# A change to a kernel

A Trainium2 kernel in raw Bass for eight cores. Each change is traced through the code before it is run; then its result is given, and at the end why.

## The inputs

From the reference program:

~~~python
kernel_name = 'mk_prb_d1_jaxref_2048_8f03e5'
def setup_inputs(seed: int = 0):
    np.random.seed(seed)
    _w = jnp.asarray
    def _L0_attn_setup():
        import jax, jax.numpy as jnp
        import numpy as np
        N_HEADS = 16
        D_HEAD = 128
        D_MODEL = 2048
        MAXLEN = 2048
        key = jax.random.key(seed)
        ks = jax.random.split(key, 9)
        b, t = (2, 2048)
        hd = N_HEADS * D_HEAD
        init = 0.02
        return {'x': jax.random.normal(ks[0], (b, t, D_MODEL), dtype=jnp.float32), 'Wq': jax.random.normal(ks[1], (D_MODEL, hd), dtype=jnp.float32) * init, 'bq': jnp.zeros((hd,), dtype=jnp.float32), 'Wk': jax.random.normal(ks[2], (D_MODEL, hd), dtype=jnp.float32) * init, 'bk': jnp.zeros((hd,), dtype=jnp.float32), 'Wv': jax.random.normal(ks[3], (D_MODEL, hd), dtype=jnp.float32) * init, 'bv': jnp.zeros((hd,), dtype=jnp.float32), 'Wo': jax.random.normal(ks[4], (hd, D_MODEL), dtype=jnp.float32) * init, 'bo': jnp.zeros((D_MODEL,), dtype=jnp.float32)}
    _L0_attn_in = _L0_attn_setup()
    def _L0_ffn_setup():
        import jax, jax.numpy as jnp
        import numpy as np
        GROUP_SIZE = 64
        def ternary_quant(w_fp32, g=GROUP_SIZE):
            w = w_fp32.astype(jnp.bfloat16)
            w_g = w.reshape(-1, g)
            scale = jnp.clip(jnp.mean(jnp.abs(w_g), axis=-1, keepdims=True), 1e-08, None)
            q = jnp.clip(jnp.round(w_g / scale), -1, 1)
            w_hat = (q * scale).reshape(w.shape)
            return w + jax.lax.stop_gradient(w_hat - w)
        def rms_norm(x):
            eps = jnp.finfo(x.dtype).eps.astype(jnp.float32)
            xf = x.astype(jnp.float32)
            inv = jax.lax.rsqrt(jnp.mean(xf * xf, axis=-1, keepdims=True) + eps)
            return (xf * inv).astype(x.dtype)
        key = jax.random.key(seed)
        k1, k2, k3 = jax.random.split(key, 3)
        B, S, D = (2, 2048, 2048)
        H = 4 * D
        x = jax.random.normal(k1, (B, S, D), dtype=jnp.float32).astype(jnp.bfloat16)
        w_gate_up = jax.random.normal(k2, (2 * H, D), dtype=jnp.float32) * 0.02
        w_proj = jax.random.normal(k3, (D, H), dtype=jnp.float32) * 0.02
        return {'x': x, 'w_gate_up': w_gate_up, 'w_proj': w_proj}
    _L0_ffn_in = _L0_ffn_setup()
    _d = {
        "L0_attn_x": _L0_attn_in["x"],
        "L0_attn_Wq": _L0_attn_in["Wq"],
        "L0_attn_bq": _L0_attn_in["bq"],
        "L0_attn_Wk": _L0_attn_in["Wk"],
        "L0_attn_bk": _L0_attn_in["bk"],
        "L0_attn_Wv": _L0_attn_in["Wv"],
        "L0_attn_bv": _L0_attn_in["bv"],
        "L0_attn_Wo": _L0_attn_in["Wo"],
        "L0_attn_bo": _L0_attn_in["bo"],
        "L0_ffn_w_gate_up": _L0_ffn_in["w_gate_up"],
        "L0_ffn_w_proj": _L0_ffn_in["w_proj"],
    }
    _x0 = _d["L0_attn_x"]
    _d["L0_attn_x"] = jax.random.normal(jax.random.fold_in(jax.random.key(seed), 1), (4, 2048, 2048), dtype=_x0.dtype)
    del _x0
    return _d
~~~

## The kernel

This version passes the check below. Parts that the changes do not touch are left out, as marked.

~~~python
import numpy as np
import ml_dtypes
import concourse.bass as bass
import concourse.mybir as mybir
from concourse.bass_utils import run_bass_kernel_spmd
BF = ml_dtypes.bfloat16
F32 = mybir.dt.float32
BF16 = mybir.dt.bfloat16
U32 = mybir.dt.uint32
AF = mybir.ActivationFunctionType
AL = mybir.AluOpType
AX = mybir.AxisListType
T = 2048
TQ = 1024
D = 2048
NH = 16
NC_ = 16
FFH = 8192
EPS_LN = 1e-5
EPS_RMS = float(np.finfo(np.float32).eps)
SCL = float(1.0 / np.float32(np.sqrt(np.float64(128))))
BIG = 1.0e30
NGU = 64
NDN = 32
NPR = NGU + NDN
# ... lines 26 to 29 left out
def pieces(i):
    n = 256 * (i + 1)
    return [n] if i < 4 else [1024, n - 1024]
# ... lines 33 to 49 left out
UNITS, FILLS = proj_units()
UNIT_AT = {u: n for n, u in enumerate(UNITS)}
def head_items(h):
    n = len(FILLS[h][1])
    return [x for x in (HEAD8 if n > 4 else HEAD4) if x[0] != "F" or x[1] < n]
def build_nc():
    nc = bass.Bass("TRN2", target_bir_lowering=False, dynamic_dma_scratch_size=8192)
    def din(name, shape, dt=F32):
        return nc.dram_tensor(name, shape, dt, kind="ExternalInput").ap()
    x_d = din("x_p", [16, 128, D])
    xt_d = din("x_t", [16, 128, TQ])
    wq_d = din("wq_p", [16, 128, D])
    wk_d = din("wk_p", [16, 128, D])
    wv_d = din("wv_p", [4, 128, 16 * 512])
    wo_d = din("wo_p", [16, 128, D])
    wf_d = din("wf_p", [NPR, 128, 4096])
    bias_d = din("bias_p", [128, 64])
    mask_d = din("mask_p", [128, 256])
    on4_d = din("on4", [128, 128], BF16)
    out_d = nc.dram_tensor("out", [16, 128, TQ], F32, kind="ExternalOutput").ap()
    acc_d = nc.dram_tensor("accd", [16, 128, TQ], F32, kind="Internal").ap()
    SB = nc.SBUF_PARTITION_SIZE_BYTES
    BASE = 8192 + 512
    KB = 1024
    def at(name, cols, dt, o):
        n = cols * (2 if dt == BF16 else 4)
        assert o >= BASE and o + n <= SB, (name, o, n)
        return nc.alloc_sbuf_tensor_at(name, [128, cols], dt, offset=o)
    o = BASE
    bias = at("bias", 64, F32, o); o += 256
    mask = at("mask", 256, F32, o); o += KB
    on4 = at("on4s", 128, BF16, o); o += 256
    onf = at("onf", 128, F32, o); o += 512
    bqs = at("bqs", 16, F32, o); o += 64
    st = [at("st%d" % i, 24, F32, o + 128 * i) for i in range(2)]; o += 256
    sm = [at("sm%d" % i, 8, F32, o + 32 * i) for i in range(4)]; o += 128
    C2 = o
    silu = [at("silu%d" % i, 512, F32, o + 2 * KB * i) for i in range(2)]; o += 4 * KB
    hsq = at("hsq", 512, F32, o); o += 2 * KB
    acc = at("acc", 1024, F32, o); o += 4 * KB
    gs = at("gs", 256, F32, o); o += KB
    ghi = at("ghi", 256, BF16, o); o += 512
    glo = at("glo", 256, BF16, o); o += 512
    sc = [at("sc%d" % i, 256, BF16, o + 512 * i) for i in range(2)]; o += KB
    RW = o
    w = [at("w%d" % i, 4096, BF16, RW + 8 * KB * i) for i in range(4)]
    a2 = at("a2", 4096, BF16, RW + 32 * KB)
    XO = RW + 40 * KB
    XT = [at("XT_own", 16 * TQ, BF16, XO)]
    HO = XO + 32 * KB
    assert HO + 128 * KB <= SB, (HO, SB)
    Hb = at("Hb", 64 * TQ, BF16, HO)
    V = [at("V%d" % i, 16 * 512, BF16, HO + 16 * KB * i) for i in range(2)]
    PTB = at("PTB", 16 * 512, BF16, HO + 32 * KB)
    WvB = at("WvB", 16 * 512, BF16, HO + 32 * KB)
    WvA = at("WvA", 16 * 512, BF16, HO + 48 * KB)
    XT.append(at("XT_oth", 16 * TQ, BF16, HO + 64 * KB))
    Qb = at("Qb", 16 * TQ, BF16, HO + 96 * KB)
    Xf = [at("Xf%d" % i, D, F32, HO + 96 * KB + 8 * KB * i) for i in range(3)]
    XN = [at("XN%d" % i, D, BF16, HO + 120 * KB + 4 * KB * i) for i in range(2)]
    KT = [at("KT%d" % i, T, BF16, C2 + 4 * KB * i) for i in range(2)]
    Ss = [at("Ss%d" % i, T, F32, RW + 8 * KB * i) for i in range(2)]
    Pb = [at("Pb%d" % i, T, BF16, RW + 16 * KB + 4 * KB * i) for i in range(2)]
    Wk = [at("Wk%d" % i, D, BF16, RW + 24 * KB + 4 * KB * i) for i in range(2)]
    PTA = at("PTA", 8 * 512, BF16, RW + 32 * KB)
    Wq = [at("Wq%d" % i, D, BF16, RW + 4 * KB * i) for i in range(6)]
    Wo = [at("Wo%d" % i, D, BF16, HO + 64 * KB + 4 * KB * i) for i in range(3)]
    xr = [at("xr%d" % i, TQ, F32, HO + 76 * KB + 4 * KB * i) for i in range(2)]
    ev = [at("ev%d" % i, TQ, F32, HO + 84 * KB + 4 * KB * i) for i in range(2)]
    inv = at("inv", TQ, F32, XO)
    act_ = [at("act%d" % i, TQ, F32, XO + 4 * KB * (1 + i)) for i in range(3)]
    ost = [at("ost%d" % i, TQ, F32, XO + 4 * KB * (4 + i)) for i in range(3)]
    PS = nc.alloc_psum_tensor("PS", [128, 4096], F32)
    def bank(n, lo=0, hi=512):
        return PS[:, n * 512 + lo:n * 512 + hi]
    names = ["cst", "misc", "dve", "x_ld0", "x_ld1", "x_ld2", "ln_var", "ln_std", "xn_done",
             "xt_st0", "xt_st1", "pu_mm", "pu_ev", "s_mm", "s_ev", "ex_done", "p_done",
             "pt_st0", "pt_st1", "pv_mm", "o_ev", "om_mm", "om_ev", "g_mm", "red", "hi_done",
             "lo_done", "sc_done", "abs_done", "qt_done", "pr_mm", "gu_mm", "silu_done", "h_done",
             "sq_done", "acc_done", "rms_mm", "rms_std", "inv_done", "dn_mm", "dn_ev",
             "wk_ld0", "wk_ld1", "wv2_ld", "wv3_ld"]
    names += ["wvA_ld%d" % i for i in range(4)] + ["wvB_ld%d" % i for i in range(4)]
    names += ["wq_ld%d" % i for i in range(6)] + ["wo_ld%d" % i for i in range(3)]
    names += ["xr_ld0", "xr_ld1", "ev_st0", "ev_st1"] + ["w_ld%d" % i for i in range(4)]
    names += ["ac_ld%d" % i for i in range(3)] + ["out_st%d" % i for i in range(3)]
    S = {n: nc.alloc_semaphore(n) for n in names}
    def w_stat(j, u, c):
        k = (u * 16 + c) * 128
        return w[j % 4][:, k:k + 128]
# ... lines 139 to 187 left out
    def pe_pv(e, h, half):
        g = h // 4
        n = 4 * h + 2 * (half + 1)
        e.wait_ge(S["pu_ev"], UNIT_AT[("V", g, 15)] + 1)
        e.wait_ge(S["pt_st0"], 16 * n)
        e.wait_ge(S["pt_st1"], 16 * n)
        if h:
            e.wait_ge(S["o_ev"], 2 * h - 1 + half)
        last = 7 if half == 0 else 15
        pt = PTB if half else PTA
        for j in range(last + 1):
            i0 = max(0, j // 2 - 4 * half)
            ii = e.matmul(bank(6 + half, i0 * 128, 512),
                          V[g % 2][:, j * 512 + (h % 4) * 128:j * 512 + (h % 4) * 128 + 128],
                          pt[:, j * 512 + i0 * 128:(j + 1) * 512],
                          start=(j == 0), stop=(j == last))
        ii.then_inc(S["pv_mm"], 1)
    def pe_gsum(e, j):
        e.wait_ge(S["hi_done"], j + 1)
        if j >= 2:
            e.wait_ge(S["sc_done"], j - 1)
        e.matmul(bank(6 + j % 2, 0, 256), on4[:, :], ghi[:, :], start=True, stop=False)
        e.wait_ge(S["lo_done"], j + 1)
        e.matmul(bank(6 + j % 2, 0, 256), on4[:, :], glo[:, :], start=False,
                 stop=True).then_inc(S["g_mm"], 1)
    def pe_oproj(e, dd, half, h0, h1):
        for h in range(h0, h1):
            ii = e.matmul(bank(2 * (dd % 3) + half), Wo[dd % 3][:, h * 128:(h + 1) * 128],
                          Qb[:, h * TQ + half * 512:h * TQ + half * 512 + 512],
                          start=(h == 0), stop=(h == 15))
        return ii
    def pe_prog(e):
        for n in range(FILLS[0][0]):
            pe_unit(e, n)
        for h in range(NH):
            for kind, i in head_items(h):
# ... lines 224 to 229 left out
                elif h:
                    pe_pv(e, h - 1, 1)
        e.wait_ge(S["o_ev"], 30)
        e.wait_ge(S["pu_ev"], len(UNITS))
        for dd in (2, 0, 1):
# ... lines 235 to 239 left out
        pe_pv(e, 15, 1)
        e.wait_ge(S["o_ev"], 32)
        for dd in range(16):
            if dd >= 3:
                e.wait_ge(S["wo_ld%d" % (dd % 3)], 16 * (dd // 3 + 1))
                e.wait_ge(S["om_ev"], 2 * (dd - 3) + 2)
            for half in range(2):
                pe_oproj(e, dd, half, 15 if dd < 3 else 0, 16).then_inc(S["om_mm"], 1)
            if dd == 8:
                pe_gsum(e, 0)
            if dd == 13:
                pe_gsum(e, 1)
        for j in range(NGU):
            e.wait_ge(S["qt_done"], j + 1)
            for half in range(2):
                n = 2 * j + half
                bk = 2 * ((n + 1) % 3)
                if n < 3:
                    e.wait_ge(S["om_ev"], 2 * 16 - 4 + 2 * n if n < 2 else 32)
                else:
                    e.wait_ge(S["h_done"], n - 2)
                for u in range(2):
                    for c in range(16):
                        k = c * TQ + half * 512
                        ii = e.matmul(bank(bk + u), w_stat(j, u, c), XT[0][:, k:k + 512],
                                      start=(c == 0), stop=(c == 15))
                ii.then_inc(S["gu_mm"], 1)
                if half == 0:
                    pe_gsum(e, j + 2)
        for dd in range(16):
            bk = 2 * ((dd + 2) % 3)
            if dd == 0:
                e.wait_ge(S["h_done"], 2 * NGU)
            elif dd >= 3:
                e.wait_ge(S["dn_ev"], 2 * (dd - 3) + 2)
            for q in range(2):
                j = NGU + 2 * dd + q
                e.wait_ge(S["qt_done"], j + 1)
                for u in range(2):
                    for c in range(16):
                        k = ((2 * q + u) * 16 + c)
                        for half in range(2):
                            ii = e.matmul(bank(bk + half), w_stat(j, u, c),
                                          Hb[:, k * TQ + half * 512:k * TQ + half * 512 + 512],
                                          start=(k == 0), stop=(k == 63))
                    if u == 0 and j + 2 < NPR:
                        pe_gsum(e, j + 2)
                ii.then_inc(S["dn_mm"], 1)
                if dd == 0 and q == 0:
                    e.wait_ge(S["acc_done"], 2 * NGU + 1)
                    for half in range(2):
                        ii = e.matmul(bank(2 * ((dd + 3) % 3) + half), onf[:, :],
                                      acc[:, half * 512:(half + 1) * 512], start=True, stop=True)
                    ii.then_inc(S["rms_mm"], 1)
                if dd == 0 and q == 1:
                    e.wait_ge(S["inv_done"], 1)
    def act_unit(e, n):
        kind, a, b = UNITS[n]
        bk = 4 + n % 2
        e.wait_ge(S["pu_mm"], n + 1)
        if kind == "V":
            if a >= 2 and b == 0:
                e.wait_ge(S["pv_mm"], 8 * (a - 1))
            ii = e.activation(V[a % 2][:, b * 512:(b + 1) * 512], bank(bk), AF.Copy)
        elif kind == "Q":
            dst = Qb[:, :].rearrange("p (h i c r) -> p h i c r", h=16, i=8, c=16)[:, b::2, :, a, :]
            src = bank(bk).rearrange("p (k r i) -> p k i r", k=8, r=8)
            ii = e.activation(dst, src, AF.Identity, bias=bqs[:, a:a + 1], scale=-SCL)
        else:
            dst = KT[a % 2][:, :].rearrange("p (k s x) -> p k s x", s=2, x=128)
            dst = dst[:, 4 * (b % 2):4 * (b % 2) + 4, b // 2, :]
            src = bank(bk).rearrange("p (k x) -> p k x", x=128)
            ii = e.activation(dst, src, AF.Identity, bias=bias[:, 16 + a:17 + a])
        ii.then_inc(S["pu_ev"], 1)
    def act_std(e, b):
        e.wait_ge(S["ln_var"], b + 1)
        e.activation(sm[b % 2][:, 3:4], sm[b % 2][:, 2:3], AF.Sqrt).then_inc(S["ln_std"], 1)
    def act_exp(e, n):
        h, i = n // 8, n % 8
        nk = 256 * (i + 1)
        e.wait_ge(S["s_ev"], 12 * h + PIECE0[i + 1])
        e.activation(Ss[n % 2][:, 0:nk], Ss[n % 2][:, 0:nk], AF.Exp, bias=sm[n % 2][:, 4:5],
                     scale=-1.0, accum_out=sm[n % 2][:, 5:6]).then_inc(S["ex_done"], 1)
    def act_o(e, h, half):
        e.wait_ge(S["pv_mm"], 2 * h + half + 1)
        e.activation(Qb[:, h * TQ + half * 512:h * TQ + half * 512 + 512], bank(6 + half),
                     AF.Identity, bias=bias[:, 32 + h:33 + h]).then_inc(S["o_ev"], 1)
    def act_abs(e, j):
        e.wait_ge(S["w_ld%d" % (j % 4)], 16 * (j // 4 + 1))
        if j:
            e.wait_ge(S["qt_done"], j)
        e.activation(a2[:, :], w[j % 4][:, :], AF.Abs, scale=2.0).then_inc(S["abs_done"], 1)
    def act_hi(e, j):
        e.wait_ge(S["red"], j + 1)
        if j:
            e.wait_ge(S["g_mm"], j)
        e.activation(ghi[:, :], gs[:, :], AF.Copy).then_inc(S["hi_done"], 1)
    def act_silu(e, n):
        bk = 2 * ((n + 1) % 3)
        e.wait_ge(S["gu_mm"], n + 1)
        if n >= 2:
            e.wait_ge(S["h_done"], n - 1)
        e.activation(silu[n % 2][:, :], bank(bk), AF.Silu).then_inc(S["silu_done"], 1)
    def act_sq(e, n):
        j, half = n // 2, n % 2
        e.wait_ge(S["h_done"], n + 1)
        if n:
            e.wait_ge(S["acc_done"], n + 1)
        e.activation(hsq[:, :], Hb[:, j * TQ + half * 512:j * TQ + half * 512 + 512],
                     AF.Square).then_inc(S["sq_done"], 1)
    def act_prog(e):
        e.wait_ge(S["cst"], 48)
        e.activation(bqs[:, :], bias[:, 0:16], AF.Copy, scale=-SCL).then_inc(S["misc"], 1)
        e.wait_ge(S["misc"], 1)
        for b in range(4):
            act_std(e, b)
        for b in range(16):
            act_unit(e, 2 * b)
            act_unit(e, 2 * b + 1)
            if b + 4 < 16:
                act_std(e, b + 4)
        for n in range(32, FILLS[0][0]):
            act_unit(e, n)
        for h in range(NH):
            for kind, i in head_items(h):
                if kind == "S":
                    act_exp(e, 8 * h + i)
                elif kind == "F":
                    act_unit(e, FILLS[h][0] + i)
                elif kind == "A":
                    act_o(e, h, 0)
                elif h:
                    act_o(e, h - 1, 1)
        act_o(e, 15, 1)
        act_abs(e, 0)
        act_hi(e, 0)
        act_abs(e, 1)
        act_hi(e, 1)
        for j in range(NGU):
            if j:
                act_silu(e, 2 * j - 1)
            act_hi(e, j + 2)
            if j:
                act_sq(e, 2 * j - 1)
            act_silu(e, 2 * j)
            act_abs(e, j + 2)
            act_sq(e, 2 * j)
        act_silu(e, 2 * NGU - 1)
        act_hi(e, NGU + 2)
        act_sq(e, 2 * NGU - 1)
        act_abs(e, NGU + 2)
        e.wait_ge(S["rms_mm"], 1)
        e.wait_ge(S["dve"], dve_at["eps"])
        for half in range(2):
            ii = e.activation(inv[:, half * 512:(half + 1) * 512], bank(half), AF.Sqrt,
                              bias=sm[2][:, 0:1], scale=1.0 / FFH)
        ii.then_inc(S["rms_std"], 1)
        for j in range(NGU + 3, NPR):
            act_hi(e, j)
            act_abs(e, j)
    chain = [0]
    dve_at = {}
    def own(e, ii):
        ii.then_inc(S["dve"], 1)
        chain[0] += 1
        e.wait_ge(S["dve"], chain[0])
    def dve_ln(e, b):
        xf, s, m = Xf[b % 3], st[b % 2], sm[b % 2]
        e.wait_ge(S["x_ld%d" % (b % 3)], 16 * (b // 3 + 1))
        for k in range(4):
            ii = e.bn_stats(s[:, 6 * k:6 * k + 6], xf[:, k * 512:(k + 1) * 512])
        own(e, ii)
        if b >= 2:
            e.wait_ge(S["xn_done"], b - 1)
        own(e, e.bn_aggr(m[:, 0:2], s[:, :]))
        e.tensor_scalar(m[:, 2:3], m[:, 1:2], EPS_LN, None, AL.add).then_inc(S["ln_var"], 1)
        e.wait_ge(S["ln_std"], b + 1)
        own(e, e.reciprocal(m[:, 6:7], m[:, 3:4]))
        if b >= 2:
            e.wait_ge(S["xt_st%d" % (b % 2)], 16 * (b // 2))
        e.tensor_scalar(XN[b % 2][:, :], xf[:, :], m[:, 0:1], m[:, 6:7], AL.subtract,
                        AL.mult).then_inc(S["xn_done"], 1)
    def dve_evict(e, n):
        h, i = n // 8, n % 8
        s, m = Ss[n % 2], sm[n % 2]
        nk = 256 * (i + 1)
        ps = pieces(i)
# ... lines 427 to 431 left out
        for k, c in enumerate(ps):
# ... lines 433 to 443 left out
            if lastp:
                own(e, ii)
                e.tensor_scalar(s[:, nk - 256:nk], s[:, nk - 256:nk], 1.0, start, AL.mult,
                                AL.min, accum_out=m[:, 4:5]).then_inc(S["s_ev"], 1)
            else:
                ii.then_inc(S["s_ev"], 1)
                e.wait_ge(S["s_ev"], p0 + k + 1)
            col += c
    def dve_norm(e, n):
        nk = 256 * (n % 8 + 1)
        m = sm[n % 2]
        e.wait_ge(S["ex_done"], n + 1)
        own(e, e.reciprocal(m[:, 3:4], m[:, 5:6]))
        if n >= 2:
            e.wait_ge(S["pt_st%d" % (n % 2)], 16 * (n // 2))
        e.tensor_scalar(Pb[n % 2][:, 0:nk], Ss[n % 2][:, 0:nk], m[:, 3:4], None,
                        AL.mult).then_inc(S["p_done"], 1)
    def dve_red(e, j):
        e.wait_ge(S["w_ld%d" % (j % 4)], 16 * (j // 4 + 1))
        if j:
            e.wait_ge(S["lo_done"], j)
            e.wait_ge(S["hi_done"], j)
        e.tensor_reduce(gs[:, :].rearrange("p (u m) -> p u m", u=2),
                        w[j % 4][:, :].rearrange("p (u c m) -> p u m c", u=2, c=16),
                        AX.X, AL.add, apply_absolute_value=True).then_inc(S["red"], 1)
    def dve_scale(e, j):
        e.wait_ge(S["g_mm"], j + 1)
        if j >= 2:
            e.wait_ge(S["qt_done"], j - 1)
        e.tensor_scalar(sc[j % 2][:, :], bank(6 + j % 2, 0, 256), 1.0 / 64, 1e-8, AL.mult,
                        AL.max).then_inc(S["sc_done"], 1)
    def dve_quant(e, j):
        e.wait_ge(S["sc_done"], j + 1)
        e.wait_ge(S["abs_done"], j + 1)
        a4 = a2[:, :].rearrange("p (u c m) -> p u c m", u=2, c=16)
        s4 = sc[j % 2][:, :].rearrange("p (u m) -> p u m", u=2).unsqueeze(2).broadcast_to(
            [128, 2, 16, 128])
        e.tensor_tensor(a4, a4, s4, AL.is_gt)
        for u in range(2):
            w3 = w[j % 4][:, u * 2048:(u + 1) * 2048].bitcast(U32).rearrange(
                "p (c m) -> p c m", c=16)
            s3 = sc[j % 2][:, u * 128:(u + 1) * 128].bitcast(U32).unsqueeze(1).broadcast_to([128, 16, 64])
            ii = e.scalar_tensor_tensor(w3, w3, 0x80008000, s3, AL.bitwise_and, AL.bitwise_or)
        own(e, ii)
        e.tensor_tensor(w[j % 4][:, :], w[j % 4][:, :], a2[:, :], AL.mult).then_inc(
            S["qt_done"], 1)
    def dve_h(e, n):
        j, half = n // 2, n % 2
        bk = 2 * ((n + 1) % 3)
        e.wait_ge(S["silu_done"], n + 1)
        if n == 16:
            e.wait_ge(S["ev_st0"], 16 * 8)
            e.wait_ge(S["ev_st1"], 16 * 8)
        e.tensor_tensor(Hb[:, j * TQ + half * 512:j * TQ + half * 512 + 512], silu[n % 2][:, :],
                        bank(bk + 1), AL.mult).then_inc(S["h_done"], 1)
    def dve_acc(e, n):
        half = n % 2
        e.wait_ge(S["sq_done"], n + 1)
        e.wait_ge(S["acc_done"], max(n, 1))
        a = acc[:, half * 512:(half + 1) * 512]
        e.tensor_tensor(a, a, hsq[:, :], AL.add).then_inc(S["acc_done"], 1)
    def dve_om(e, dd):
        for half in range(2):
            hs = slice(half * 512, (half + 1) * 512)
            e.wait_ge(S["om_mm"], 2 * dd + half + 1)
            if half == 0:
                e.wait_ge(S["xr_ld%d" % (dd % 2)], 16 * (dd // 2 + 1))
                if dd >= 2:
                    e.wait_ge(S["ev_st%d" % (dd % 2)], 16 * (dd // 2))
            e.scalar_tensor_tensor(ev[dd % 2][:, hs], bank(2 * (dd % 3) + half),
                                   bias[:, 48 + dd:49 + dd], xr[dd % 2][:, hs],
                                   AL.add, AL.add).then_inc(S["om_ev"], 1)
    def dve_out(e, dd):
        for half in range(2):
            hs = slice(half * 512, (half + 1) * 512)
            if half == 0:
                e.wait_ge(S["dn_mm"], 2 * dd + 2)
                e.wait_ge(S["inv_done"], 1)
                e.wait_ge(S["ac_ld%d" % (dd % 3)], 16 * (dd // 3 + 1))
                if dd >= 3:
                    e.wait_ge(S["out_st%d" % (dd % 3)], 16 * (dd // 3))
            own(e, e.tensor_tensor(ost[dd % 3][:, hs], bank(2 * ((dd + 2) % 3) + half), inv[:, hs],
                                   AL.mult))
            e.tensor_tensor(ost[dd % 3][:, hs], ost[dd % 3][:, hs], act_[dd % 3][:, hs],
                            AL.add).then_inc(S["dn_ev"], 1)
    def dve_prog(e):
        e.memset(onf[:, :], 1.0)
        own(e, e.memset(sm[2][:, 0:1], EPS_RMS))
        dve_at["eps"] = chain[0]
        e.wait_ge(S["cst"], 48)
        for b in range(16):
            dve_ln(e, b)
        for h in range(NH):
            for kind, i in head_items(h):
                if kind == "S":
                    n = 8 * h + i
                    dve_evict(e, n)
                    if n:
                        dve_norm(e, n - 1)
        dve_norm(e, 127)
        for dd in range(16):
            dve_om(e, dd)
            if dd == 4:
                e.memset(acc[:, :], 0.0).then_inc(S["acc_done"], 1)
                dve_red(e, 0)
            if dd == 8:
                dve_scale(e, 0)
                dve_quant(e, 0)
            if dd == 10:
                dve_red(e, 1)
            if dd == 13:
                dve_scale(e, 1)
        for j in range(NPR):
            if j + 2 < NPR:
                dve_red(e, j + 2)
            if 0 < j <= NGU:
                dve_h(e, 2 * j - 1)
            if j + 1 < NPR:
                dve_quant(e, j + 1)
            if 0 < j <= NGU:
                dve_acc(e, 2 * j - 1)
            if j + 2 < NPR:
                dve_scale(e, j + 2)
            if j < NGU:
                dve_h(e, 2 * j)
                dve_acc(e, 2 * j)
            if j == NGU:
                e.wait_ge(S["rms_std"], 1)
                e.reciprocal(inv[:, :], inv[:, :]).then_inc(S["inv_done"], 1)
            if j > NGU and (j - NGU) % 2 == 0:
                dve_out(e, (j - NGU) // 2 - 1)
        dve_out(e, 15)
    def pool_wk(e, h):
        if h >= 2:
            e.wait_ge(S["pu_mm"], UNIT_AT[("K", h - 2, 3)] + 1)
        e.dma_start(out=Wk[h % 2][:, :], in_=wk_d[h]).then_inc(S["wk_ld%d" % (h % 2)], 16)
    def pool_w(e, j):
        if j >= 4:
            e.wait_ge(S["gu_mm"] if j - 4 < NGU else S["dn_mm"],
                      2 * (j - 4) + 2 if j - 4 < NGU else j - 4 - NGU + 1)
        e.dma_start(out=w[j % 4][:, :].rearrange("p (u n) -> p u n", u=2),
                    in_=wf_d[j].rearrange("p (u n) -> p u n", u=2)).then_inc(
            S["w_ld%d" % (j % 4)], 16)
    def pool_lo(e, j):
        e.wait_ge(S["hi_done"], j + 1)
        if j:
            e.wait_ge(S["g_mm"], j)
        e.tensor_tensor(glo[:, :], gs[:, :], ghi[:, :], AL.subtract).then_inc(S["lo_done"], 1)
    def pool_wv(e, tile, g, q, sem):
        e.dma_start(out=tile[:, q * 2048:(q + 1) * 2048],
                    in_=wv_d[g][:, q * 2048:(q + 1) * 2048]).then_inc(S[sem], 16)
    def pool_prog(e):
# ... lines 596 to 618 left out
        for dd in range(3):
# ... lines 620 to 622 left out
        pool_w(e, 1)
        e.wait_ge(S["pt_st0"], 16 * 64)
        e.wait_ge(S["pt_st1"], 16 * 64)
        for dd in range(3, 16):
            e.wait_ge(S["om_mm"], 2 * (dd - 3) + 2)
            e.dma_start(out=Wo[dd % 3][:, :], in_=wo_d[dd]).then_inc(S["wo_ld%d" % (dd % 3)], 16)
            if dd == 8:
                pool_lo(e, 0)
                pool_w(e, 2)
            if dd == 13:
                pool_lo(e, 1)
                pool_w(e, 3)
        for j in range(NPR):
            if j >= 1 and j + 3 < NPR:
                pool_w(e, j + 3)
            if j + 2 < NPR:
                pool_lo(e, j + 2)
    def sp_prog(e):
        e.dma_start(out=bias[:, :], in_=bias_d).then_inc(S["cst"], 16)
        e.dma_start(out=mask[:, :], in_=mask_d).then_inc(S["cst"], 16)
        e.dma_start(out=on4[:, :], in_=on4_d).then_inc(S["cst"], 16)
        for b in range(3):
            e.dma_start(out=Xf[b][:, :], in_=x_d[b]).then_inc(S["x_ld%d" % b], 16)
        for b in range(16):
            e.wait_ge(S["xn_done"], b + 1)
            if b + 3 < 16:
                e.dma_start(out=Xf[b % 3][:, :], in_=x_d[b + 3]).then_inc(S["x_ld%d" % (b % 3)], 16)
            dst = XT[b % 2][:, :].rearrange("p (k s) -> p k s", k=16)
            e.dma_start(out=dst[:, :, (b // 2) * 128:(b // 2) * 128 + 128], in_=XN[b % 2][:, :],
                        transpose=True).then_inc(S["xt_st%d" % (b % 2)], 16)
        for n in range(128):
            h, i = n // 8, n % 8
            half, k = i // 4, i % 4
            nb = 2 * (i + 1)
            e.wait_ge(S["p_done"], n + 1)
            if h and k == 0:
                e.wait_ge(S["pv_mm"], 2 * h - 1 + half)
            pt = (PTB if half else PTA)[:, :].rearrange("p (j q) -> p j q", q=512)
            e.dma_start(out=pt[:, 0:nb, k * 128:(k + 1) * 128], in_=Pb[n % 2][:, 0:nb * 128],
                        transpose=True).then_inc(S["pt_st%d" % (n % 2)], 16)
            if n == 124:
                e.wait_ge(S["pu_mm"], len(UNITS))
                for dd in range(2):
                    e.dma_start(out=xr[dd][:, :], in_=xt_d[dd]).then_inc(S["xr_ld%d" % dd], 16)
        for dd in range(16):
            e.wait_ge(S["om_ev"], 2 * dd + 2)
            e.dma_start(out=acc_d[dd], in_=ev[dd % 2][:, :]).then_inc(S["ev_st%d" % (dd % 2)], 16)
            if dd + 2 < 16:
                e.dma_start(out=xr[dd % 2][:, :], in_=xt_d[dd + 2]).then_inc(
                    S["xr_ld%d" % (dd % 2)], 16)
        e.wait_ge(S["ev_st0"], 16 * 8)
        e.wait_ge(S["ev_st1"], 16 * 8)
        e.wait_ge(S["gu_mm"], 2 * NGU)
        for dd in range(3):
            e.dma_start(out=act_[dd][:, :], in_=acc_d[dd]).then_inc(S["ac_ld%d" % dd], 16)
        for dd in range(16):
            e.wait_ge(S["dn_ev"], 2 * dd + 2)
            e.dma_start(out=out_d[dd], in_=ost[dd % 3][:, :]).then_inc(S["out_st%d" % (dd % 3)], 16)
            if dd + 3 < 16:
                e.dma_start(out=act_[dd % 3][:, :], in_=acc_d[dd + 3]).then_inc(
                    S["ac_ld%d" % (dd % 3)], 16)
        e.wait_ge(S["out_st0"], 16 * 6)
        e.wait_ge(S["out_st1"], 16 * 5)
        e.wait_ge(S["out_st2"], 16 * 5)
    with nc.Block() as block:
        @block.vector
        def _(v):
            dve_prog(v)
        @block.tensor
        def _(t):
            pe_prog(t)
        @block.scalar
        def _(s):
            act_prog(s)
        @block.gpsimd
        def _(g):
            pool_prog(g)
        @block.sync
        def _(sy):
            sp_prog(sy)
    return nc
def offsets(half):
    c = np.arange(16).reshape(2, 8)
    c = c[::-1] if half else c
    return (16 * np.arange(8)[None, None, :] + c[:, :, None]).reshape(-1)
def host_prep(inputs):
    x = np.asarray(inputs["L0_attn_x"], np.float32)
    def rows(m):
        return np.asarray(m, np.float32).reshape(128, 16, -1)
    def tiles(m, order):
        t = m.reshape(128, 16, -1, 128)[:, :, order, :]
        return np.ascontiguousarray(t.transpose(2, 0, 1, 3)).reshape(len(order), 128, -1)
# ... lines 715 to 723 left out
    p = np.ascontiguousarray(p).reshape(32, 128, 4096)
    wf = np.concatenate([g, p], axis=0)
    bq = np.asarray(inputs["L0_attn_bq"], np.float32).reshape(16, 128)
    bk = np.asarray(inputs["L0_attn_bk"], np.float32).reshape(16, 128)
    bv = np.asarray(inputs["L0_attn_bv"], np.float32).reshape(16, 128)
    bo = np.asarray(inputs["L0_attn_bo"], np.float32).reshape(16, 128)
    on4 = np.kron(np.eye(32), np.ones((4, 4))).astype(BF)
    shared = {}
    for half in range(2):
        heads = [h + half if h % 2 == 0 else h - half for h in range(16)]
        chunks = [(c // 8 ^ half) * 8 + c % 8 for c in range(16)]
        off = offsets(half)
        later = off[None, :] > off[:, None]
        mask = np.zeros((128, 256), np.float32)
        mask[:, 0:128] = np.where(later, BIG, 0.0)
        mask[:, 128:256] = 0.0 if half else BIG
        v = tiles(wv, heads).reshape(4, 4, 128, 16, 128).transpose(0, 2, 3, 1, 4)
        own = np.concatenate([128 * (2 * i + half) + off for i in range(8)])
        blocks = np.concatenate([128 * h + off for h in heads])
        shared[half] = ({
            "wq_p": tiles(wq, chunks), "wk_p": tiles(wk, heads),
            "wv_p": np.ascontiguousarray(v).reshape(4, 128, -1),
            "wo_p": np.ascontiguousarray(wo[heads].transpose(2, 1, 0, 3)).reshape(16, 128, -1),
            "wf_p": wf, "mask_p": mask, "on4": on4,
            "bias_p": np.ascontiguousarray(
                np.concatenate([bq[chunks], bk[heads], bv[heads], bo], axis=0).T),
        }, own, blocks)
    maps, owns = [], []
    for core in range(8):
        b, half = core // 2, core % 2
        m, own, blocks = shared[half]
        xp = x[b][blocks].reshape(16, 128, 128, 16).transpose(0, 1, 3, 2)
        maps.append({**m, "x_p": np.ascontiguousarray(xp).reshape(16, 128, D),
                     "x_t": np.ascontiguousarray(x[b][own].T).reshape(16, 128, TQ)})
        owns.append(own)
    return maps, owns
def host_gather(results, owns):
    out = np.empty((4, T, D), dtype=np.float32)
    for core in range(8):
        out[core // 2][owns[core]] = np.asarray(results[core]["out"]).reshape(D, TQ).T
    return out
def kernel(**inputs):
    nc = build_nc()
    in_maps, owns = host_prep(inputs)
    res = run_bass_kernel_spmd(nc, in_maps, core_ids=list(range(8)))
    return host_gather(res.results, owns)
~~~

## The check

Each version is built for the chip and then run in the instruction-level simulator with its race detector on. The run must end, and the outputs must be finite and agree with the reference within bounds. A version can fail by a data race, a semaphore race, a deadlock, NaN or inf, wrong values, a read of memory that it has not written, or a refusal by the build. The simulator fills memory that was never written with NaN and refuses most reads of bytes that still belong to an earlier tile.

## Change 1, to the kernel above

~~~diff
--- before.py
+++ after.py
@@ -66,6 +66,7 @@
     bias_d = din("bias_p", [128, 64])
     mask_d = din("mask_p", [128, 256])
     on4_d = din("on4", [128, 128], BF16)
+    onh_d = din("onh", [128, 256], BF16)
     out_d = nc.dram_tensor("out", [16, 128, TQ], F32, kind="ExternalOutput").ap()
     acc_d = nc.dram_tensor("accd", [16, 128, TQ], F32, kind="Internal").ap()
     SB = nc.SBUF_PARTITION_SIZE_BYTES
@@ -79,21 +80,18 @@
     bias = at("bias", 64, F32, o); o += 256
     mask = at("mask", 256, F32, o); o += KB
     on4 = at("on4s", 128, BF16, o); o += 256
-    onf = at("onf", 128, F32, o); o += 512
+    onh = at("onhs", 256, BF16, o); o += 512
     bqs = at("bqs", 16, F32, o); o += 64
     st = [at("st%d" % i, 24, F32, o + 128 * i) for i in range(2)]; o += 256
     sm = [at("sm%d" % i, 8, F32, o + 32 * i) for i in range(4)]; o += 128
     C2 = o
-    silu = [at("silu%d" % i, 512, F32, o + 2 * KB * i) for i in range(2)]; o += 4 * KB
-    hsq = at("hsq", 512, F32, o); o += 2 * KB
-    acc = at("acc", 1024, F32, o); o += 4 * KB
-    gs = at("gs", 256, F32, o); o += KB
-    ghi = at("ghi", 256, BF16, o); o += 512
-    glo = at("glo", 256, BF16, o); o += 512
+    silu = [at("silu%d" % i, 512, BF16, o + KB * i) for i in range(2)]; o += 2 * KB
+    hsq = [at("hsq%d" % i, 512, BF16, o + KB * i) for i in range(2)]; o += 2 * KB
     sc = [at("sc%d" % i, 256, BF16, o + 512 * i) for i in range(2)]; o += KB
+    a2 = [at("a20", 4096, BF16, o)]; o += 8 * KB
     RW = o
     w = [at("w%d" % i, 4096, BF16, RW + 8 * KB * i) for i in range(4)]
-    a2 = at("a2", 4096, BF16, RW + 32 * KB)
+    a2.append(at("a21", 4096, BF16, RW + 32 * KB))
     XO = RW + 40 * KB
     XT = [at("XT_own", 16 * TQ, BF16, XO)]
     HO = XO + 32 * KB
@@ -124,9 +122,9 @@
         return PS[:, n * 512 + lo:n * 512 + hi]
     names = ["cst", "misc", "dve", "x_ld0", "x_ld1", "x_ld2", "ln_var", "ln_std", "xn_done",
              "xt_st0", "xt_st1", "pu_mm", "pu_ev", "s_mm", "s_ev", "ex_done", "p_done",
-             "pt_st0", "pt_st1", "pv_mm", "o_ev", "om_mm", "om_ev", "g_mm", "red", "hi_done",
-             "lo_done", "sc_done", "abs_done", "qt_done", "pr_mm", "gu_mm", "silu_done", "h_done",
-             "sq_done", "acc_done", "rms_mm", "rms_std", "inv_done", "dn_mm", "dn_ev",
+             "pt_st0", "pt_st1", "pv_mm", "o_ev", "om_mm", "om_ev", "g_mm",
+             "sc_done", "abs_done", "qt_done", "gu_mm", "silu_done", "h_done",
+             "sq_done", "rms_mm", "rms_std", "inv_done", "inv_cp", "dn_mm", "dn_ev",
              "wk_ld0", "wk_ld1", "wv2_ld", "wv3_ld"]
     names += ["wvA_ld%d" % i for i in range(4)] + ["wvB_ld%d" % i for i in range(4)]
     names += ["wq_ld%d" % i for i in range(6)] + ["wo_ld%d" % i for i in range(3)]
@@ -203,13 +201,18 @@
                           start=(j == 0), stop=(j == last))
         ii.then_inc(S["pv_mm"], 1)
     def pe_gsum(e, j):
-        e.wait_ge(S["hi_done"], j + 1)
-        if j >= 2:
-            e.wait_ge(S["sc_done"], j - 1)
-        e.matmul(bank(6 + j % 2, 0, 256), on4[:, :], ghi[:, :], start=True, stop=False)
-        e.wait_ge(S["lo_done"], j + 1)
-        e.matmul(bank(6 + j % 2, 0, 256), on4[:, :], glo[:, :], start=False,
-                 stop=True).then_inc(S["g_mm"], 1)
+        e.wait_ge(S["abs_done"], j + 1)
+        if j:
+            e.wait_ge(S["sc_done"], j)
+        mov = a2[j % 2][:, :].rearrange("p (u c m) -> p u c m", u=2, c=16)
+        for c in range(16):
+            ii = e.matmul(bank(6, 0, 256), on4[:, :], mov[:, :, c, :],
+                          start=(c == 0), stop=(c == 15))
+        ii.then_inc(S["g_mm"], 1)
+    def pe_rms(e, n):
+        e.wait_ge(S["sq_done"], n + 1)
+        e.matmul(bank(7), onh[:, (n % 2) * 128:(n % 2) * 128 + 128], hsq[n % 2][:, :],
+                 start=(n == 0), stop=(n == 2 * NGU - 1)).then_inc(S["rms_mm"], 1)
     def pe_oproj(e, dd, half, h0, h1):
         for h in range(h0, h1):
             ii = e.matmul(bank(2 * (dd % 3) + half), Wo[dd % 3][:, h * 128:(h + 1) * 128],
@@ -266,6 +269,9 @@
                 ii.then_inc(S["gu_mm"], 1)
                 if half == 0:
                     pe_gsum(e, j + 2)
+                    if j:
+                        pe_rms(e, n - 2)
+                        pe_rms(e, n - 1)
         for dd in range(16):
             bk = 2 * ((dd + 2) % 3)
             if dd == 0:
@@ -286,13 +292,8 @@
                         pe_gsum(e, j + 2)
                 ii.then_inc(S["dn_mm"], 1)
                 if dd == 0 and q == 0:
-                    e.wait_ge(S["acc_done"], 2 * NGU + 1)
-                    for half in range(2):
-                        ii = e.matmul(bank(2 * ((dd + 3) % 3) + half), onf[:, :],
-                                      acc[:, half * 512:(half + 1) * 512], start=True, stop=True)
-                    ii.then_inc(S["rms_mm"], 1)
-                if dd == 0 and q == 1:
-                    e.wait_ge(S["inv_done"], 1)
+                    pe_rms(e, 2 * NGU - 2)
+                    pe_rms(e, 2 * NGU - 1)
     def act_unit(e, n):
         kind, a, b = UNITS[n]
         bk = 4 + n % 2
@@ -326,14 +327,11 @@
                      AF.Identity, bias=bias[:, 32 + h:33 + h]).then_inc(S["o_ev"], 1)
     def act_abs(e, j):
         e.wait_ge(S["w_ld%d" % (j % 4)], 16 * (j // 4 + 1))
-        if j:
-            e.wait_ge(S["qt_done"], j)
-        e.activation(a2[:, :], w[j % 4][:, :], AF.Abs, scale=2.0).then_inc(S["abs_done"], 1)
-    def act_hi(e, j):
-        e.wait_ge(S["red"], j + 1)
-        if j:
-            e.wait_ge(S["g_mm"], j)
-        e.activation(ghi[:, :], gs[:, :], AF.Copy).then_inc(S["hi_done"], 1)
+        if j >= 2:
+            e.wait_ge(S["qt_done"], j - 1)
+            e.wait_ge(S["g_mm"], j - 1)
+        e.activation(a2[j % 2][:, :], w[j % 4][:, :], AF.Abs, scale=2.0).then_inc(
+            S["abs_done"], 1)
     def act_silu(e, n):
         bk = 2 * ((n + 1) % 3)
         e.wait_ge(S["gu_mm"], n + 1)
@@ -343,12 +341,12 @@
     def act_sq(e, n):
         j, half = n // 2, n % 2
         e.wait_ge(S["h_done"], n + 1)
-        if n:
-            e.wait_ge(S["acc_done"], n + 1)
-        e.activation(hsq[:, :], Hb[:, j * TQ + half * 512:j * TQ + half * 512 + 512],
+        if n >= 2:
+            e.wait_ge(S["rms_mm"], n - 1)
+        e.activation(hsq[n % 2][:, :], Hb[:, j * TQ + half * 512:j * TQ + half * 512 + 512],
                      AF.Square).then_inc(S["sq_done"], 1)
     def act_prog(e):
-        e.wait_ge(S["cst"], 48)
+        e.wait_ge(S["cst"], 64)
         e.activation(bqs[:, :], bias[:, 0:16], AF.Copy, scale=-SCL).then_inc(S["misc"], 1)
         e.wait_ge(S["misc"], 1)
         for b in range(4):
@@ -372,30 +370,26 @@
                     act_o(e, h - 1, 1)
         act_o(e, 15, 1)
         act_abs(e, 0)
-        act_hi(e, 0)
         act_abs(e, 1)
-        act_hi(e, 1)
         for j in range(NGU):
             if j:
                 act_silu(e, 2 * j - 1)
-            act_hi(e, j + 2)
+            act_abs(e, j + 2)
             if j:
                 act_sq(e, 2 * j - 1)
             act_silu(e, 2 * j)
-            act_abs(e, j + 2)
             act_sq(e, 2 * j)
         act_silu(e, 2 * NGU - 1)
-        act_hi(e, NGU + 2)
+        act_abs(e, NGU + 2)
         act_sq(e, 2 * NGU - 1)
-        act_abs(e, NGU + 2)
-        e.wait_ge(S["rms_mm"], 1)
+        e.wait_ge(S["rms_mm"], 2 * NGU)
         e.wait_ge(S["dve"], dve_at["eps"])
         for half in range(2):
-            ii = e.activation(inv[:, half * 512:(half + 1) * 512], bank(half), AF.Sqrt,
-                              bias=sm[2][:, 0:1], scale=1.0 / FFH)
+            ps = slice(64 * half, 64 * half + 64)
+            ii = e.activation(inv[ps, half * 512:half * 512 + 512], PS[ps, 7 * 512:8 * 512],
+                              AF.Sqrt, bias=sm[2][ps, 0:1], scale=1.0 / FFH)
         ii.then_inc(S["rms_std"], 1)
         for j in range(NGU + 3, NPR):
-            act_hi(e, j)
             act_abs(e, j)
     chain = [0]
     dve_at = {}
@@ -458,24 +452,16 @@
             e.wait_ge(S["pt_st%d" % (n % 2)], 16 * (n // 2))
         e.tensor_scalar(Pb[n % 2][:, 0:nk], Ss[n % 2][:, 0:nk], m[:, 3:4], None,
                         AL.mult).then_inc(S["p_done"], 1)
-    def dve_red(e, j):
-        e.wait_ge(S["w_ld%d" % (j % 4)], 16 * (j // 4 + 1))
-        if j:
-            e.wait_ge(S["lo_done"], j)
-            e.wait_ge(S["hi_done"], j)
-        e.tensor_reduce(gs[:, :].rearrange("p (u m) -> p u m", u=2),
-                        w[j % 4][:, :].rearrange("p (u c m) -> p u m c", u=2, c=16),
-                        AX.X, AL.add, apply_absolute_value=True).then_inc(S["red"], 1)
     def dve_scale(e, j):
         e.wait_ge(S["g_mm"], j + 1)
         if j >= 2:
             e.wait_ge(S["qt_done"], j - 1)
-        e.tensor_scalar(sc[j % 2][:, :], bank(6 + j % 2, 0, 256), 1.0 / 64, 1e-8, AL.mult,
-                        AL.max).then_inc(S["sc_done"], 1)
+        e.tensor_scalar(sc[j % 2][:, :], bank(6, 0, 256), 1.0 / 128,
+                        1e-8, AL.mult, AL.max).then_inc(S["sc_done"], 1)
     def dve_quant(e, j):
         e.wait_ge(S["sc_done"], j + 1)
         e.wait_ge(S["abs_done"], j + 1)
-        a4 = a2[:, :].rearrange("p (u c m) -> p u c m", u=2, c=16)
+        a4 = a2[j % 2][:, :].rearrange("p (u c m) -> p u c m", u=2, c=16)
         s4 = sc[j % 2][:, :].rearrange("p (u m) -> p u m", u=2).unsqueeze(2).broadcast_to(
             [128, 2, 16, 128])
         e.tensor_tensor(a4, a4, s4, AL.is_gt)
@@ -485,7 +471,7 @@
             s3 = sc[j % 2][:, u * 128:(u + 1) * 128].bitcast(U32).unsqueeze(1).broadcast_to([128, 16, 64])
             ii = e.scalar_tensor_tensor(w3, w3, 0x80008000, s3, AL.bitwise_and, AL.bitwise_or)
         own(e, ii)
-        e.tensor_tensor(w[j % 4][:, :], w[j % 4][:, :], a2[:, :], AL.mult).then_inc(
+        e.tensor_tensor(w[j % 4][:, :], w[j % 4][:, :], a2[j % 2][:, :], AL.mult).then_inc(
             S["qt_done"], 1)
     def dve_h(e, n):
         j, half = n // 2, n % 2
@@ -496,12 +482,6 @@
             e.wait_ge(S["ev_st1"], 16 * 8)
         e.tensor_tensor(Hb[:, j * TQ + half * 512:j * TQ + half * 512 + 512], silu[n % 2][:, :],
                         bank(bk + 1), AL.mult).then_inc(S["h_done"], 1)
-    def dve_acc(e, n):
-        half = n % 2
-        e.wait_ge(S["sq_done"], n + 1)
-        e.wait_ge(S["acc_done"], max(n, 1))
-        a = acc[:, half * 512:(half + 1) * 512]
-        e.tensor_tensor(a, a, hsq[:, :], AL.add).then_inc(S["acc_done"], 1)
     def dve_om(e, dd):
         for half in range(2):
             hs = slice(half * 512, (half + 1) * 512)
@@ -518,7 +498,7 @@
             hs = slice(half * 512, (half + 1) * 512)
             if half == 0:
                 e.wait_ge(S["dn_mm"], 2 * dd + 2)
-                e.wait_ge(S["inv_done"], 1)
+                e.wait_ge(S["inv_cp"], 32)
                 e.wait_ge(S["ac_ld%d" % (dd % 3)], 16 * (dd // 3 + 1))
                 if dd >= 3:
                     e.wait_ge(S["out_st%d" % (dd % 3)], 16 * (dd // 3))
@@ -527,10 +507,9 @@
             e.tensor_tensor(ost[dd % 3][:, hs], ost[dd % 3][:, hs], act_[dd % 3][:, hs],
                             AL.add).then_inc(S["dn_ev"], 1)
     def dve_prog(e):
-        e.memset(onf[:, :], 1.0)
         own(e, e.memset(sm[2][:, 0:1], EPS_RMS))
         dve_at["eps"] = chain[0]
-        e.wait_ge(S["cst"], 48)
+        e.wait_ge(S["cst"], 64)
         for b in range(16):
             dve_ln(e, b)
         for h in range(NH):
@@ -543,33 +522,26 @@
         dve_norm(e, 127)
         for dd in range(16):
             dve_om(e, dd)
-            if dd == 4:
-                e.memset(acc[:, :], 0.0).then_inc(S["acc_done"], 1)
-                dve_red(e, 0)
-            if dd == 8:
+            if dd == 9:
                 dve_scale(e, 0)
                 dve_quant(e, 0)
-            if dd == 10:
-                dve_red(e, 1)
-            if dd == 13:
+            if dd == 14:
                 dve_scale(e, 1)
         for j in range(NPR):
-            if j + 2 < NPR:
-                dve_red(e, j + 2)
             if 0 < j <= NGU:
                 dve_h(e, 2 * j - 1)
             if j + 1 < NPR:
                 dve_quant(e, j + 1)
-            if 0 < j <= NGU:
-                dve_acc(e, 2 * j - 1)
+            if j < NGU:
+                dve_h(e, 2 * j)
+            if j == NGU:
+                e.wait_ge(S["rms_std"], 1)
+                for half in range(2):
+                    hv = inv[64 * half:64 * half + 64, half * 512:half * 512 + 512]
+                    ii = e.reciprocal(hv, hv)
+                ii.then_inc(S["inv_done"], 1)
             if j + 2 < NPR:
                 dve_scale(e, j + 2)
-            if j < NGU:
-                dve_h(e, 2 * j)
-                dve_acc(e, 2 * j)
-            if j == NGU:
-                e.wait_ge(S["rms_std"], 1)
-                e.reciprocal(inv[:, :], inv[:, :]).then_inc(S["inv_done"], 1)
             if j > NGU and (j - NGU) % 2 == 0:
                 dve_out(e, (j - NGU) // 2 - 1)
         dve_out(e, 15)
@@ -584,11 +556,6 @@
         e.dma_start(out=w[j % 4][:, :].rearrange("p (u n) -> p u n", u=2),
                     in_=wf_d[j].rearrange("p (u n) -> p u n", u=2)).then_inc(
             S["w_ld%d" % (j % 4)], 16)
-    def pool_lo(e, j):
-        e.wait_ge(S["hi_done"], j + 1)
-        if j:
-            e.wait_ge(S["g_mm"], j)
-        e.tensor_tensor(glo[:, :], gs[:, :], ghi[:, :], AL.subtract).then_inc(S["lo_done"], 1)
     def pool_wv(e, tile, g, q, sem):
         e.dma_start(out=tile[:, q * 2048:(q + 1) * 2048],
                     in_=wv_d[g][:, q * 2048:(q + 1) * 2048]).then_inc(S[sem], 16)
@@ -627,20 +594,17 @@
             e.wait_ge(S["om_mm"], 2 * (dd - 3) + 2)
             e.dma_start(out=Wo[dd % 3][:, :], in_=wo_d[dd]).then_inc(S["wo_ld%d" % (dd % 3)], 16)
             if dd == 8:
-                pool_lo(e, 0)
                 pool_w(e, 2)
             if dd == 13:
-                pool_lo(e, 1)
                 pool_w(e, 3)
         for j in range(NPR):
             if j >= 1 and j + 3 < NPR:
                 pool_w(e, j + 3)
-            if j + 2 < NPR:
-                pool_lo(e, j + 2)
     def sp_prog(e):
         e.dma_start(out=bias[:, :], in_=bias_d).then_inc(S["cst"], 16)
         e.dma_start(out=mask[:, :], in_=mask_d).then_inc(S["cst"], 16)
         e.dma_start(out=on4[:, :], in_=on4_d).then_inc(S["cst"], 16)
+        e.dma_start(out=onh[:, :], in_=onh_d).then_inc(S["cst"], 16)
         for b in range(3):
             e.dma_start(out=Xf[b][:, :], in_=x_d[b]).then_inc(S["x_ld%d" % b], 16)
         for b in range(16):
@@ -673,6 +637,11 @@
         e.wait_ge(S["ev_st0"], 16 * 8)
         e.wait_ge(S["ev_st1"], 16 * 8)
         e.wait_ge(S["gu_mm"], 2 * NGU)
+        e.wait_ge(S["inv_done"], 1)
+        for half in range(2):
+            ps, po = slice(64 * half, 64 * half + 64), slice(64 - 64 * half, 128 - 64 * half)
+            hs = slice(half * 512, half * 512 + 512)
+            e.dma_start(out=inv[po, hs], in_=inv[ps, hs]).then_inc(S["inv_cp"], 16)
         for dd in range(3):
             e.dma_start(out=act_[dd][:, :], in_=acc_d[dd]).then_inc(S["ac_ld%d" % dd], 16)
         for dd in range(16):
@@ -728,6 +697,9 @@
     bv = np.asarray(inputs["L0_attn_bv"], np.float32).reshape(16, 128)
     bo = np.asarray(inputs["L0_attn_bo"], np.float32).reshape(16, 128)
     on4 = np.kron(np.eye(32), np.ones((4, 4))).astype(BF)
+    onh = np.zeros((128, 256), BF)
+    onh[:, 0:64] = 1
+    onh[:, 192:256] = 1
     shared = {}
     for half in range(2):
         heads = [h + half if h % 2 == 0 else h - half for h in range(16)]
@@ -744,7 +716,7 @@
             "wq_p": tiles(wq, chunks), "wk_p": tiles(wk, heads),
             "wv_p": np.ascontiguousarray(v).reshape(4, 128, -1),
             "wo_p": np.ascontiguousarray(wo[heads].transpose(2, 1, 0, 3)).reshape(16, 128, -1),
-            "wf_p": wf, "mask_p": mask, "on4": on4,
+            "wf_p": wf, "mask_p": mask, "on4": on4, "onh": onh,
             "bias_p": np.ascontiguousarray(
                 np.concatenate([bq[chunks], bk[heads], bv[heads], bo], axis=0).T),
         }, own, blocks)
~~~

### Trace

1. Hunks, in order.
 - `onh_d`: new bf16 input [128,256].
 - Layout: `onf` becomes `onh` (512 B each). `silu` and `hsq` become bf16 pairs, `acc`/`gs`/`ghi`/`glo` go, `sc` moves, and `a2` becomes a pair: `a20` after `sc`, `a21` at RW+32 KB.
 - Names: `red`, `hi_done`, `lo_done`, `pr_mm`, `acc_done` go and `inv_cp` comes.
 - `pe_gsum`: 16 matmuls over `a2[j % 2]` into bank 6. `pe_rms`: new, bank 7, 128 increments of `rms_mm`.
 - `pe_prog`: `pe_rms` calls replace the `acc` matmul and the `inv_done` wait.
 - ACT: `act_abs`, `act_sq`, `cst` 64, loop order, half-partition Sqrt.
 - DVE: `dve_red`/`dve_acc` gone, `dve_scale` factor 1/128 and bank 6, quant on `a2[j % 2]`, `inv_cp` wait, loop order, half-partition reciprocal.
 - Pool: `pool_lo` gone. SP: `onh` load and two `inv` copies. Host: `onh`.

2. Space and overlays. Old C2 block: 4+2+4+1+0.5+0.5+1 = 13 KB. New: 2+2+1+8 = 13 KB. RW, XO and HO do not move.
 `KT` covers C2 to C2+8 KB, so it now lies under `silu`, `hsq`, `sc` (C2+4 KB) and the first 3 KB of `a20` (C2+5 KB). Can a new writer reach those bytes while logits still read `KT`?
 `act_abs(0)` follows `act_o(e, 15, 1)`, which waits `pv_mm` 32. PE issues that matmul after every logits matmul, and the Trainium skill's TensorE page says matmuls complete in program order. The `sc` write waits `g_mm` 1, later still. `a21` lies on `PTA`, whose reads precede `pv_mm` 32.

3. `pe_gsum` arithmetic and operands. `act_abs` writes 2|w|, exact in bf16. `mov[:, :, c, :]` is [128,2,128], 256 free elements against a 256-column output. Partition is dim 0 and the sizes agree; nothing printed requires equal free ranks.
 `on4` adds 4 partitions and the 16 c-steps accumulate, giving a 64-element sum of 2|w|. The factor 1/128 gives the mean, as the old 1/64 did on |w|. `start=(c == 0)` begins each group in bank 6.

4. Bank 6 and `a2` reuse.
 - `pe_gsum(j)` waits `sc_done` j, so `dve_scale(j-1)` has finished reading bank 6. For j=0, the `o_ev` 32 wait covers `act_o(15,0)`.
 - `act_abs(j)` waits `qt_done` j-1 and `g_mm` j-1: quant(j-2) and gsum(j-2), the previous users of that slot.
 - `dve_quant(j)` overwrites `a2[j % 2]` in place. Could PE still be reading it? It waits `sc_done` j+1, and `dve_scale(j)` waited `g_mm` j+1.

5. Removed waits on `w`. `dve_red` waited `w_ld`; now only ACT does. `dve_quant` waits `abs_done` j+1, which follows both the load and ACT's read. `pool_w(j)` waits `gu_mm` or `dn_mm`, after PE's read, after `qt_done`. The chain load, abs, quant, matmul, reload stays whole without Pool's waits on `hi_done`.

6. Early order. PE dd=8 runs gsum(0), needing `abs_done` 1, which ACT gives right after attention. DVE at dd=9 runs scale(0) and quant(0). PE dd=13 gsum(1) needs `sc_done` 1; PE at dd=13 already waits `om_ev` 22, meaning om(10), after scale(0) in DVE order. DVE's dd=14 scale(1) needs `g_mm` 2, given before om_mm 30. No cycle here.

7. Gate/up loop, first trips.
 - j=0: ACT abs(2) needs `qt_done` 1 and `g_mm` 1, both met. PE: `qt_done` 1, half 0, `gu_mm` 1, gsum(2) needing `abs_done` 3 and `sc_done` 2. DVE: quant(1), h(0), scale(2).
 - j=1: PE waits `qt_done` 2, then half 0, gsum(3), rms(0), rms(1). rms(1) needs sq(1), which needs h(1), silu(1) and `gu_mm` 2, from PE's previous trip.
 ACT trip 1: silu(1), abs(3), sq(1), silu(2), sq(2). sq(2) waits `rms_mm` 1: rms(0), issued after gsum(3), which needs abs(3), earlier in ACT order, and `sc_done` 3, scale(2) from DVE trip 0.

8. Middle trip j=30. `dve_scale(32)` is now after `dve_h(60)`. Does it block PE? h(60) needs silu(60), needing `gu_mm` 61, which PE raises before gsum(32). ACT abs(32) precedes silu(60) and needs `qt_done` 31 and `g_mm` 31, from the previous trips. sq(59) waits `rms_mm` 58, rms(57), done in PE trip 29. sq(60) waits `rms_mm` 59, rms(58), in PE trip 30 before rms(59); rms(58) needs sq(58) from ACT trip 29. No operation waits on a later one.

9. Last trips.
 - PE j=63 issues rms(124), rms(125). sq(126) and sq(127) wait `rms_mm` 125 and 126: met.
 - PE dd=0 waits `h_done` 128, runs q=0 with gsum(66): `abs_done` 67 from `act_abs(e, NGU + 2)`, `sc_done` 66 from DVE trip 63. abs(66) needs `qt_done` 65, quant(64), DVE trip 63. Then rms(126), rms(127) bring `rms_mm` to 128.
 - DVE j=64: h(127), quant(65), then `rms_std`, reciprocal, scale(66). Is there a loop through gsum(67), which needs `sc_done` 67? That is q=1, after the last rms, so `rms_mm` 128 does not depend on it. ACT runs Sqrt, then abs(67).
 - The dropped PE `inv_done` wait protected banks 0 and 1 holding the old rms result. Bank 7 holds it now; down banks are 4/5, 0/1, 2/3.

10. RMS sum. For even n the stationary has ones in columns 0:64; for odd n, `onh[:, 128:256]` has ones in its columns 64:128 (host 192:256). So bank 7 partitions 0-63 sum half 0 and 64-127 half 1, zeros added elsewhere. One `start` at n=0 writes all 128 partitions by 512 columns. The skill's PSUM page says a first matmul clears bits only in its own bank, so bank 6's repeated starts leave bank 7 alone. `hsq` slots: sq(n) waits rms(n-2). Each square gets a bf16 rounding, averaged over 8192 terms; bf16 `silu` is also a small loss beside the bf16 `Hb`.

11. `inv`. Sqrt writes `inv[0:64, 0:512]` and `inv[64:128, 512:1024]`, each with its bias and PSUM rows at the same partitions. Who writes the other quarters? The two SP copies do: 0:64 to 64:128 for columns 0:512, and 64:128 to 0:64 for 512:1024, disjoint, after `inv_done`. They land on `XT_own`, last read before `gu_mm` 128, also waited. `dve_out` waits `inv_cp` 32, the full count of both, so partial completion cannot pass it. SP's new wait delays `act_` loads only; DVE reaches `dve_out(0)` at j=66, after `inv_done` at j=64.

12. `onh` and `cst`. PE reads `onh` after `sq_done`, and `on4` after `abs_done`, both from ACT, which waited `cst` 64. DVE waits 64 too. `dve_at["eps"]` is still set in the first block traced. Parts of proj_units, pe_logits, pe_unit, dve_evict, pe_prog, pool_prog and host_prep are left out; no printed line uses a removed name.

13. Weighing. Nothing found fails. The riskiest new access is PE reading `a2` directly while ACT and DVE rewrite it, closed by `e.wait_ge(S["g_mm"], j - 1)` in `act_abs` and `sc_done` in `dve_quant`. Next is the copied half of `inv`, closed by `inv_cp` 32. The remaining doubt is a build objection to the [128,2,128] moving operand. The forecast is a pass.

Verdict before the run: it passes the check (chance of passing: 86 in 100).

### Result

The version passed the check. It also gave the right result on a Trainium2 chip.

## Why change 1 passed

A near version failed with a data race:

~~~text
PsumBankConflict: PSUM bank conflict (core 0): PE WRITE(PS) and the earlier DVE READ(PS) both use PSUM bank 6, partitions 0-31, and nothing orders them: the earlier instruction is DVE instruction #837 and engine PE is only synchronized with DVE instructions through #834.
Prior Instruction I-2013 : DVE TensorScalarPtr out=[dt.bfloat16@sc1_59_set:[[256, 128], [1, 256]]] in=[dt.float32@PS_set+3328:[[4096, 128], [1, 256]], 0.0078125, 0.00000001] op0=AluOpType.mult reverse0=False op1=AluOpType.max reverse1=False apply_transpose=False is_tensor_scalar_addr=False is_scalar_tensor_tensor=False is_tensor_tensor_scan=False negate_second_output=False  update:S[sc_done]++1
[cut]
~~~

From that version to this one:

~~~diff
--- before.py
+++ after.py
@@ -203,9 +203,9 @@
     def pe_gsum(e, j):
         e.wait_ge(S["abs_done"], j + 1)
-        if j >= 2:
-            e.wait_ge(S["sc_done"], j - 1)
+        if j:
+            e.wait_ge(S["sc_done"], j)
         mov = a2[j % 2][:, :].rearrange("p (u c m) -> p u c m", u=2, c=16)
         for c in range(16):
-            ii = e.matmul(bank(6, 256 * (j % 2), 256 * (j % 2) + 256), on4[:, :], mov[:, :, c, :],
+            ii = e.matmul(bank(6, 0, 256), on4[:, :], mov[:, :, c, :],
                           start=(c == 0), stop=(c == 15))
         ii.then_inc(S["g_mm"], 1)
@@ -457,5 +457,5 @@
         if j >= 2:
             e.wait_ge(S["qt_done"], j - 1)
-        e.tensor_scalar(sc[j % 2][:, :], bank(6, 256 * (j % 2), 256 * (j % 2) + 256), 1.0 / 128,
+        e.tensor_scalar(sc[j % 2][:, :], bank(6, 0, 256), 1.0 / 128,
                         1e-8, AL.mult, AL.max).then_inc(S["sc_done"], 1)
     def dve_quant(e, j):
~~~

The place most open to breakage is PSUM bank 6. `pe_gsum` now writes every block's group sum there, while `dve_scale` reads the previous one on another engine. Before, blocks alternated between banks 6 and 7, so waiting for the scale two blocks back was enough; bank 7 now holds the running `pe_rms` sum.

The line that keeps it right is `e.wait_ge(S["sc_done"], j)` under `if j:`. `sc_done` reaches j only when `dve_scale(j-1)` has finished reading.

The near version kept `if j >= 2` with `sc_done` j-1 and put odd blocks in columns 256 to 511 of bank 6. Its message names a PE write and the DVE read that writes `sc1`, at `PS_set+3328`: 3328 = 6 × 512 + 256, the odd half of bank 6. That wait covers `dve_scale(j-2)` only, so the next, even block's write was unordered with the odd block's read. The columns are disjoint, but the PSUM page makes the bank and 32-partition quadrant the unit of conflict, and the message says the same.

`pe_gsum` reading `a2` directly is safe too: `act_abs` waits `g_mm` j-1 before refilling a slot, and `dve_quant(j)` waits `sc_done` j+1, which follows `g_mm` j+1.

The trace in hindsight. The forecast was right. Step 4 decided it: `sc_done` j means `dve_scale(j-1)` has finished with bank 6. Step 13 ranked the `a2` read as riskiest and did not list bank 6, where the near version broke, although step 4 had closed it.

Step 9 is right in "The dropped PE `inv_done` wait protected banks 0 and 1": the old product went to `bank(2 * ((dd + 3) % 3) + half)` with dd=0, which is banks 0 and 1, and `inv_done` follows the reciprocal that waits `rms_std`, which is raised after ACT's reads of those banks.

The pass settles the doubt about the [128,2,128] moving operand. Step 12 named most of the left-out parts and did not rest on them.

To carry over. When a change moves alternating PSUM results from two banks into one, check that each TensorE write waits for the other engine's read of the immediately preceding block, even if the two use disjoint columns.
